# A change to a kernel

A Trainium2 kernel in raw Bass for eight cores. Each change is traced through the code before it is run; then its result is given, and at the end why.

## The inputs

The reference program's inputs, by name, type and shape, before any split over the cores:

~~~text
dense_ctx: float32 [2048, 16]
ids: int32 [2048, 32]
tbl_0: float32 [12500, 256]
tbl_1: float32 [1000, 256]
tbl_2: float32 [1250, 256]
tbl_3: float32 [12500, 256]
tbl_4: float32 [1250, 256]
tbl_5: float32 [1250, 256]
tbl_6: float32 [1000, 256]
tbl_7: float32 [12500, 256]
tbl_8: float32 [12500, 256]
tbl_9: float32 [1250, 256]
tbl_10: float32 [1250, 256]
tbl_11: float32 [1250, 256]
tbl_12: float32 [1250, 256]
tbl_13: float32 [1250, 256]
tbl_14: float32 [1250, 256]
tbl_15: float32 [1250, 256]
tbl_16: float32 [1250, 256]
tbl_17: float32 [12500, 256]
tbl_18: float32 [1000, 256]
tbl_19: float32 [1250, 256]
tbl_20: float32 [12500, 256]
tbl_21: float32 [12500, 256]
tbl_22: float32 [1250, 256]
tbl_23: float32 [1000, 256]
tbl_24: float32 [1000, 256]
tbl_25: float32 [1000, 256]
tbl_26: float32 [1250, 256]
tbl_27: float32 [1250, 256]
tbl_28: float32 [1000, 256]
tbl_29: float32 [1250, 256]
tbl_30: float32 [1250, 256]
tbl_31: float32 [1000, 256]
W_top1: float32 [512, 512]
b_top1: float32 [512]
W_top2: float32 [512, 256]
b_top2: float32 [256]
W_top3: float32 [256, 1]
~~~

## The kernel

This version passes the check below.

~~~python
from contextlib import ExitStack
import concourse.bass as bass
from concourse import mybir
P = 128
F32 = mybir.dt.float32
F32R = mybir.dt.float32r
I32 = mybir.dt.int32
U32 = mybir.dt.uint32
ALU = mybir.AluOpType
ACT = mybir.ActivationFunctionType
CORES = 8
N_FEAT = 32
DEPTH = 256
HALVES = DEPTH // P
N_DENSE = 16
TILES = 2
ROWS = TILES * P
LOOKED = (1, 6, 18, 23, 24)
N_LOOK = len(LOOKED)
GATHERED = tuple(f for f in range(N_FEAT) if f not in LOOKED)
F = len(GATHERED)
SLOTS = GATHERED + LOOKED
ROW_TILES = 8
CHUNKS = 2 * N_LOOK
CHUNK_TILES = ROW_TILES // 2
GATHERS = ROWS * F // P
UNITS = GATHERS // 2
UNIT = 2 * P
LAST_UNIT = UNITS - 1
assert UNITS * UNIT == ROWS * F
X_RING = 28
PACE = 320
STAGE_RING = 3
PART_RING = 5
ONEHOT_RING = 4
IDS_FIRST = 2
QUAD = P // N_FEAT
Q = P // QUAD
QUADS = TILES * Q
GROUP = 4
PAIR = 2 * N_FEAT
GROUPS = QUADS // GROUP
TILE_GROUPS = Q // GROUP
K_TILES = 4
B = 8
BLOCKS = ((8, 0), (16, 0), (24, 0), (24, 16))
SQUARES = (8, 24)
EARLY_BLOCKS, LATE_BLOCKS = (1, 2), (0, 3)
T_COLUMNS = (slice(16, 24), slice(24, 32), slice(0, 16))
T_PIECES = len(T_COLUMNS)
WARM_FIRST, WARM_LAST = 28, 8
LOOK_AT = {n: (2 * n, 2 * n + 1) for n in range(N_LOOK)}
DOTS_FROM = N_LOOK - 1
QUADS_A_STEP = 5
def quads_until(step):
    if step < DOTS_FROM:
        return 0
    whole = UNIT * min(step, UNITS) // F // QUAD
    return whole if step >= UNITS else min(whole, QUADS_A_STEP * (step - DOTS_FROM + 1))
def groups_until(step):
    return quads_until(step) // GROUP
FIRST_DONE = next(step for step in range(UNITS) if quads_until(step) >= Q)
STAGES = (None, None, "turn", "layer1a", "layer1b", "layer2", "layer3")
FIRST_TILE_AT = {FIRST_DONE + k: what for k, what in enumerate(STAGES)}
LAYER1_PARTS = {"layer1a": (0, 1), "layer1b": (2, 3)}
def by_dve(u):
    if u <= DOTS_FROM:
        return u in (DOTS_FROM - 2, DOTS_FROM)
    if FIRST_DONE < u <= FIRST_DONE + 2:
        return False
    return u % 2 == 0 and u != LAST_UNIT
def copied_by_dve(u):
    return sum(by_dve(v) or v == LAST_UNIT for v in range(u))
def copied_by_act(u):
    return sum(not by_dve(v) for v in range(u))
def unit_spans(u):
    spans, at = [], 0
    while at < UNIT:
        row, slot = divmod(UNIT * u + at, F)
        left = UNIT - at
        if slot or left < F:
            piece = (at, row, 1, slot, min(F - slot, left))
        else:
            piece = (at, row, left // F, 0, F)
        spans.append(piece)
        at += piece[2] * piece[4]
    return spans
def row_places():
    return [(q // Q, Q * j + q % Q) for q in range(QUADS) for j in range(QUAD)]
def operand_rows():
    def row(a, b):
        i, m = sorted((SLOTS[a], SLOTS[b]))
        return i * (2 * N_FEAT - i - 1) // 2 + (m - i - 1)
    n_pairs = N_FEAT * (N_FEAT - 1) // 2
    rows = []
    for m0, i0 in BLOCKS:
        for m in range(m0, m0 + B):
            for i in range(i0, i0 + 2 * B):
                if m == i:
                    rows.append(n_pairs + B * SQUARES.index(m0) + m - m0)
                elif m0 <= i < m:
                    rows.append(row(i - B, m - B))
                else:
                    rows.append(row(i, m))
    assert sorted(rows) == list(range(n_pairs + N_DENSE))
    return rows
def build(nc, ids, ids_looked, joined, tables, dense, w1, b1, w2, b2, w3, y):
    H1, H2 = w1.shape[2], w2.shape[2]
    M1, M2 = H1 // P, H2 // P
    TABLE_P = tables[0].shape[0]
    TABLE_SPLIT = TABLE_P // 16 * 16
    with ExitStack() as ctx:
        def sb(name, shape, dt=F32):
            return ctx.enter_context(nc.sbuf_tensor(name, shape, dt))
        def ps(name, shape):
            return ctx.enter_context(nc.psum_tensor(name, shape, F32))
        def sem(name):
            return ctx.enter_context(nc.semaphore(name))
        ids_sb = sb("ids_sb", [P, 2, GATHERS], I32)
        rows_sb = sb("rows_sb", [P, GATHERS], U32)
        X = sb("X", [P, X_RING, DEPTH])
        pace = sb("pace", [P, PACE])
        XT = sb("XT", [P, HALVES, ROWS, N_FEAT])
        ids_all = sb("ids_all", [P, N_LOOK, ROWS], I32)
        row_of = sb("row_of", [P, ROW_TILES])
        stage = [sb(f"stage{k}", [P, ROW_TILES, DEPTH]) for k in range(STAGE_RING)]
        def chunk_of(q):
            n, c = divmod(q, 2)
            return stage[n % STAGE_RING][0:TABLE_P, CHUNK_TILES * c:CHUNK_TILES * (c + 1), :]
        part_hi = [sb(f"part_hi{k}", [P, CHUNK_TILES, DEPTH], F32R) for k in range(PART_RING)]
        part_lo = [sb(f"part_lo{k}", [P, CHUNK_TILES, DEPTH], F32R) for k in range(PART_RING)]
        onehot = [sb(f"onehot{k}", [P, CHUNK_TILES, ROWS], F32R) for k in range(ONEHOT_RING)]
        Z = sb("Z", [P, N_FEAT, Q])
        T = sb("T", [P, 2, N_FEAT, N_FEAT // 2])
        TT = sb("TT", [P, K_TILES, P])
        h1 = sb("h1", [P, M1, P])
        h2 = sb("h2", [P, M2, P])
        y_sb = sb("y_sb", [1, TILES, P])
        dense_sb = sb("dense_sb", [P, TILES, N_DENSE])
        w1_sb = sb("w1_sb", [P, K_TILES, H1])
        w2_sb = sb("w2_sb", [P, M1, H2])
        w3_sb = sb("w3_sb", [P, M2])
        b1_sb = sb("b1_sb", [P, M1])
        b2_sb = sb("b2_sb", [P, M2])
        ident = sb("ident", [P, P])
        below = sb("below", [P, B, B])
        xt_ps = [ps(f"xt_ps{k}", [P, HALVES, UNIT]) for k in range(2)]
        dots_ps = [ps(f"dots_ps{k}", [P, GROUP, P]) for k in range(2)]
        def turned_rows(u, h):
            return xt_ps[h][:, 0, :] if u == LAST_UNIT else xt_ps[u % 2][:, h, :]
        banks = [ps(f"bank{k}", [P, 4, P]) for k in range(4)]
        look_ps = [[banks[2 * k + h][:, 0:2, :].rearrange("p a b -> p (a b)") for h in range(HALVES)] for k in range(2)]
        turn_banks = [banks[0:3], [xt_ps[0][:, :, :].rearrange("p h (k b) -> p (h k) b", b=P),
                                   dots_ps[0],
                                   xt_ps[1][:, :, :].rearrange("p h (k b) -> p (h k) b", b=P)]]
        TURNED_AT = {EARLY_BLOCKS[0]: (0, 0), EARLY_BLOCKS[1]: (1, 0), LATE_BLOCKS[0]: (2, 0), LATE_BLOCKS[1]: (2, 1)}
        H2_BANK = (0, 1)
        Y_BANK = 2
        WARM_BANK = 3
        ids_landed = sem("ids_landed")
        ids_all_landed = sem("ids_all_landed")
        ids_rest_landed = sem("ids_rest_landed")
        table_landed = [sem(f"table_landed{n}") for n in range(N_LOOK)]
        dense_landed = sem("dense_landed")
        w1_landed = sem("w1_landed")
        w2_landed = sem("w2_landed")
        small_landed = sem("small_landed")
        gathered = [sem(f"gathered{g}") for g in range(GATHERS)]
        paced = sem("paced")
        rows_ready = sem("rows_ready")
        row_of_ready = sem("row_of_ready")
        hi_ready = sem("hi_ready")
        lo_ready = sem("lo_ready")
        onehot_ready = sem("onehot_ready")
        looked_up = sem("looked_up")
        looked_stored = sem("looked_stored")
        ident_zeroed = sem("ident_zeroed")
        ident_ready = sem("ident_ready")
        below_ready = sem("below_ready")
        turned = sem("turned")
        xt_by_dve = sem("xt_by_dve")
        xt_by_act = sem("xt_by_act")
        dots_done = sem("dots_done")
        z_by_dve = sem("z_by_dve")
        z_by_act = sem("z_by_act")
        z_turned = sem("z_turned")
        squares_set = sem("squares_set")
        t_ready = sem("t_ready")
        c_turned = sem("c_turned")
        tt_by_dve = sem("tt_by_dve")
        tt_by_act = sem("tt_by_act")
        h1_summed = sem("h1_summed")
        h1_by_act = sem("h1_by_act")
        h1_by_dve = sem("h1_by_dve")
        h2_summed = sem("h2_summed")
        h2_by_act = sem("h2_by_act")
        h2_by_dve = sem("h2_by_dve")
        y_summed = sem("y_summed")
        y_ready = sem("y_ready")
        y_stored = sem("y_stored")
        block = ctx.enter_context(nc.Block())
        @block.sync
        def _(sp):
            def load_table(n):
                if n >= STAGE_RING:
                    sp.wait_ge(lo_ready, 2 * (n - STAGE_RING + 1))
                for rows in (slice(0, TABLE_SPLIT), slice(TABLE_SPLIT, TABLE_P)):
                    sp.dma_start(stage[n % STAGE_RING][rows, :, :], tables[n][rows, :, :]).then_inc(table_landed[n], 16)
            sp.dma_start(ids_sb[:, :, :], ids).then_inc(ids_landed, 16)
            def load_ids(n, end):
                sp.dma_start(ids_all[:, n:end, :],
                             ids_looked[:, n:end, :].broadcast_to([P, end - n, ROWS])).then_inc(ids_rest_landed if n else ids_all_landed, 16)
            load_ids(0, IDS_FIRST)
            load_table(0)
            load_ids(IDS_FIRST, N_LOOK)
            for n in range(1, N_LOOK):
                load_table(n)
            sp.dma_start(dense_sb[:, :, :], dense).then_inc(dense_landed, 16)
            sp.dma_start(w1_sb[:, :, :], w1).then_inc(w1_landed, 16)
            sp.dma_start(w2_sb[:, :, :], w2).then_inc(w2_landed, 16)
            sp.dma_start(b1_sb[:, :], b1).then_inc(small_landed, 16)
            sp.dma_start(b2_sb[:, :], b2).then_inc(small_landed, 16)
            sp.dma_start(w3_sb[:, :], w3).then_inc(small_landed, 16)
            sp.wait_ge(y_ready, TILES)
            sp.dma_start(y, y_sb[:, :, :].rearrange("o t b -> o (t b)")).then_inc(y_stored, 16)
            sp.wait_ge(y_stored, 16)
        @block.gpsimd
        def _(pool):
            pool.iota(row_of[:, :], pattern=[[1, ROW_TILES]], base=0, channel_multiplier=ROW_TILES,
                      allow_small_or_imprecise_dtypes=True).then_inc(row_of_ready, 1)
            pool.memset(ident[:, :], 0.0).then_inc(ident_zeroed, 1)
            pool.wait_ge(ident_zeroed, 1)
            pool.affine_select(out=ident[:, :], in_=ident[:, :], compare_op=ALU.not_equal, fill=1.0,
                               base=0, pattern=[[-1, P]], channel_multiplier=1).then_inc(ident_ready, 1)
            pool.memset(below[:, :, :], 1.0).then_inc(below_ready, 1)
            pool.wait_ge(below_ready, 1)
            pool.affine_select(out=below[:, :, :], in_=below[:, :, :], compare_op=ALU.is_gt, fill=0.0, base=0,
                               pattern=[[1, B], [-1, B]], channel_multiplier=0).then_inc(below_ready, 1)
            pool.wait_ge(rows_ready, 1)
            for g in range(GATHERS):
                if g > 0:
                    if g >= X_RING and g % 2 == 0:
                        pool.wait_ge(turned, (g - X_RING) // 2 + 1)
                    pool.memset(pace[:, :], 0.0).then_inc(paced, 1)
                    pool.wait_ge(paced, g)
                pool.indirect_dma_start(
                    X[:, g % X_RING, :], None, joined, bass.IndirectOffsetOnAxis(rows_sb[:, g:g + 1], 0)
                ).then_inc(gathered[g], 16)
        @block.tensor
        def _(pe):
            def wait_copied(u):
                if copied_by_dve(u):
                    pe.wait_ge(xt_by_dve, copied_by_dve(u))
                if copied_by_act(u):
                    pe.wait_ge(xt_by_act, copied_by_act(u))
            def turn_unit(u):
                if u >= 2:
                    wait_copied(u if u == LAST_UNIT else u - 1)
                for e in range(2):
                    g = 2 * u + e
                    pe.wait_ge(gathered[g], 16)
                    for h in range(HALVES):
                        last = pe.transpose(turned_rows(u, h)[:, e * P:(e + 1) * P], X[:, g % X_RING, h * P:(h + 1) * P],
                                            ident[:, :])
                last.then_inc(turned, 1)
            def keep_warm(turns):
                for _ in range(turns):
                    pe.transpose(banks[WARM_BANK][:, 0, :], ident[:, :], ident[:, :])
            def look_up(q):
                n, c = divmod(q, 2)
                pe.wait_ge(onehot_ready, q + 1)
                for part, ready in ((part_hi, hi_ready), (part_lo, lo_ready)):
                    pe.wait_ge(ready, q + 1)
                    for h in range(HALVES):
                        if c == 0 and n > 1 and part is part_hi:
                            pe.wait_ge(looked_stored, HALVES * (n - 2) + h + 1)
                        for r in range(CHUNK_TILES):
                            last = pe.matmul(look_ps[n % 2][h], part[q % PART_RING][0:TABLE_P, r, h * P:(h + 1) * P],
                                             onehot[q % ONEHOT_RING][0:TABLE_P, r, :],
                                             start=c == 0 and part is part_hi and r == 0,
                                             stop=c == 1 and part is part_lo and r == CHUNK_TILES - 1)
                        if part is part_lo:
                            last.then_inc(looked_up, 1)
            def dots(first, end):
                for q in range(first, end):
                    g, place = divmod(q, GROUP)
                    if q == 0:
                        pe.wait_ge(looked_stored, HALVES * N_LOOK)
                    if g >= 2 and place == 0:
                        pe.wait_ge(z_by_dve, g - 1)
                        pe.wait_ge(z_by_act, g - 1)
                    for h in range(HALVES):
                        for p in range(QUAD // 2):
                            rows = XT[:, h, QUAD * q + 2 * p:QUAD * q + 2 * (p + 1), :].rearrange("p b f -> p (b f)")
                            last = pe.matmul(dots_ps[g % 2][PAIR * p:PAIR * (p + 1), place, 0:PAIR], rows, rows,
                                             start=(h == 0), stop=(h == HALVES - 1))
                    if place == GROUP - 1:
                        last.then_inc(dots_done, 1)
            def turn_c(t, blocks):
                if t > 0:
                    pe.wait_ge(y_ready, t)
                for k in blocks:
                    bank, place = TURNED_AT[k]
                    m0, i0 = BLOCKS[k]
                    if k in EARLY_BLOCKS:
                        pe.wait_ge(z_turned, T_PIECES * t + EARLY_BLOCKS.index(k) + 1)
                    else:
                        pe.wait_ge(t_ready, t + 1)
                    pe.transpose(turn_banks[t][bank][:, place, :], T[:, i0 // (2 * B), m0:m0 + B, :].rearrange("p m i -> p (m i)"),
                                 ident[:, :]).then_inc(c_turned, 1)
            def layer1(t, m, blocks):
                for k in blocks:
                    if k in EARLY_BLOCKS:
                        pe.wait_ge(tt_by_act, len(EARLY_BLOCKS) * t + EARLY_BLOCKS.index(k) + 1)
                    else:
                        pe.wait_ge(tt_by_dve, t + 1)
                    last = pe.matmul(banks[m][:, m, :], w1_sb[:, k, m * P:(m + 1) * P], TT[:, k, :],
                                     start=(k == EARLY_BLOCKS[0]), stop=(k == LATE_BLOCKS[-1]))
                if LATE_BLOCKS[-1] in blocks:
                    last.then_inc(h1_summed, 1)
            def layer2(t):
                for k in range(M1):
                    if k == 0:
                        pe.wait_ge(h1_by_dve, M1 // 2 * t + 1)
                    pe.wait_ge((h1_by_act, h1_by_dve)[k % 2], M1 // 2 * t + k // 2 + 1)
                    for m in range(M2):
                        last = pe.matmul(banks[H2_BANK[m]][:, m, :], w2_sb[:, k, m * P:(m + 1) * P], h1[:, k, :],
                                         start=(k == 0), stop=(k == M1 - 1))
                        if k == M1 - 1:
                            last.then_inc(h2_summed, 1)
            def layer3(t):
                for k in range(M2):
                    pe.wait_ge((h2_by_act, h2_by_dve)[k], t + 1)
                    last = pe.matmul(banks[Y_BANK][0:1, 3, :], w3_sb[:, k:k + 1], h2[:, k, :],
                                     start=(k == 0), stop=(k == M2 - 1))
                last.then_inc(y_summed, 1)
            pe.wait_ge(ident_ready, 1)
            keep_warm(WARM_FIRST)
            for step in range(UNITS):
                for q in LOOK_AT.get(step, ()):
                    look_up(q)
                if step != LAST_UNIT:
                    turn_unit(step)
                if quads_until(step) > quads_until(step - 1):
                    wait_copied(step)
                    dots(quads_until(step - 1), quads_until(step))
                what = FIRST_TILE_AT.get(step)
                if what == "turn":
                    turn_c(0, EARLY_BLOCKS + LATE_BLOCKS)
                if what == "layer1a":
                    pe.wait_ge(w1_landed, 16)
                    pe.wait_ge(w2_landed, 16)
                    pe.wait_ge(small_landed, 48)
                for m in LAYER1_PARTS.get(what, ()):
                    layer1(0, m, EARLY_BLOCKS + LATE_BLOCKS)
                if what == "layer2":
                    layer2(0)
                if what == "layer3":
                    layer3(0)
            turn_unit(LAST_UNIT)
            wait_copied(UNITS)
            dots(quads_until(UNITS - 1), QUADS)
            keep_warm(WARM_LAST)
            turn_c(TILES - 1, EARLY_BLOCKS)
            for k in EARLY_BLOCKS:
                for m in range(M1):
                    layer1(TILES - 1, m, (k,))
                    if k == EARLY_BLOCKS[1] and m == 0:
                        turn_c(TILES - 1, LATE_BLOCKS)
            for m in range(M1):
                layer1(TILES - 1, m, LATE_BLOCKS)
            layer2(TILES - 1)
            layer3(TILES - 1)
        def copy_turned(engine_copy, u):
            for at, row, rows, slot, slots in unit_spans(u):
                done = engine_copy(XT[:, :, row:row + rows, slot:slot + slots],
                                   xt_ps[u % 2][:, :, at:at + rows * slots].rearrange("p h (b f) -> p h b f", f=slots))
            return done
        def copy_last_turned(engine_copy, h):
            for at, row, rows, slot, slots in unit_spans(LAST_UNIT):
                done = engine_copy(XT[:, h, row:row + rows, slot:slot + slots],
                                   turned_rows(LAST_UNIT, h)[:, at:at + rows * slots].rearrange("p (b f) -> p b f", f=slots))
            return done
        def copy_dots(engine_copy, g, samples):
            first = GROUP * g % Q
            for j in samples:
                lanes, own = slice(N_FEAT * j, N_FEAT * (j + 1)), slice(N_FEAT * (j % 2), N_FEAT * (j % 2 + 1))
                done = engine_copy(Z[lanes, :, first:first + GROUP].rearrange("p m q -> p q m"), dots_ps[g % 2][lanes, :, own])
            return done
        @block.vector
        def _(dve):
            def make_lo(q):
                dve.wait_ge(hi_ready, q + 1)
                for r in range(CHUNK_TILES):
                    done = dve.tensor_tensor(part_lo[q % PART_RING][0:TABLE_P, r, :], chunk_of(q)[:, r, :],
                                             part_hi[q % PART_RING][0:TABLE_P, r, :].bitcast(F32), ALU.subtract)
                done.then_inc(lo_ready, 1)
            def make_onehot(q):
                n, c = divmod(q, 2)
                if n == IDS_FIRST and c == 0:
                    dve.wait_ge(ids_rest_landed, 16)
                if q >= ONEHOT_RING:
                    dve.wait_ge(looked_up, HALVES * (q - ONEHOT_RING + 1))
                for r in range(CHUNK_TILES):
                    place = CHUNK_TILES * c + r
                    row = row_of[0:TABLE_P, place:place + 1].broadcast_to([TABLE_P, ROWS])
                    done = dve.tensor_tensor(onehot[q % ONEHOT_RING][0:TABLE_P, r, :], ids_all[0:TABLE_P, n, :], row, ALU.is_equal)
                done.then_inc(onehot_ready, 1)
            def group_dots(g):
                dve.wait_ge(dots_done, g + 1)
                copy_dots(dve.tensor_copy, g, range(0, QUAD // 2)).then_inc(z_by_dve, 1)
            def turn_z(t):
                dve.wait_ge(z_by_dve, TILE_GROUPS * (t + 1))
                dve.wait_ge(z_by_act, TILE_GROUPS * (t + 1))
                if t > 0:
                    dve.wait_ge(c_turned, K_TILES * t)
                for columns in T_COLUMNS:
                    dve.transpose(T[:, :, columns, :].rearrange("p c m i -> p m c i"), Z[:, columns, :]).then_inc(z_turned, 1)
                if t == 0:
                    dve.wait_ge(below_ready, 2)
                    dve.wait_ge(dense_landed, 16)
                dve.wait_ge(z_turned, T_PIECES * (t + 1))
                def square(m):
                    return T[:, m // (2 * B), m:m + B, m % (2 * B):m % (2 * B) + B]
                for m in SQUARES:
                    done = dve.copy_predicated(square(m), below[:, :, :].bitcast(U32), square(m - B))
                done.then_inc(squares_set, 1)
                dve.wait_ge(squares_set, t + 1)
                for s, m in enumerate(SQUARES):
                    half = T[:, m // (2 * B), :, :].rearrange("p m i -> p (m i)")
                    at = m * 2 * B + m % (2 * B)
                    diagonal = half[:, at:at + (B - 1) * (2 * B + 1) + 1:2 * B + 1]
                    done = dve.tensor_copy(diagonal, dense_sb[:, t, B * s:B * s + B])
                done.then_inc(t_ready, 1)
            def operand(t):
                dve.wait_ge(c_turned, K_TILES * (t + 1))
                dve.tensor_copy(TT[:, 0:K_TILES:3, :], turn_banks[t][2][:, 0:2, :]).then_inc(tt_by_dve, 1)
            def relu1(t, m):
                dve.wait_ge(h1_summed, M1 * t + m + 1)
                dve.tensor_scalar(h1[:, m, :], banks[m][:, m, :], b1_sb[:, m:m + 1], 0.0,
                                  ALU.add, ALU.max).then_inc(h1_by_dve, 1)
            def relu2(t):
                m = 1
                dve.wait_ge(h2_summed, M2 * t + m + 1)
                dve.tensor_scalar(h2[:, m, :], banks[H2_BANK[m]][:, m, :], b2_sb[:, m:m + 1], 0.0,
                                  ALU.add, ALU.max).then_inc(h2_by_dve, 1)
            dve.wait_ge(ids_landed, 16)
            dve.tensor_tensor(rows_sb[:, :], ids_sb[:, 0, :], ids_sb[:, 1, :], ALU.add).then_inc(rows_ready, 1)
            dve.wait_ge(row_of_ready, 1)
            dve.wait_ge(ids_all_landed, 16)
            make_onehot(0)
            make_onehot(1)
            make_lo(0)
            make_lo(1)
            for q in range(2, ONEHOT_RING):
                make_onehot(q)
                make_lo(q)
            for step in range(UNITS):
                if by_dve(step):
                    dve.wait_ge(turned, step + 1)
                    copy_turned(dve.tensor_copy, step).then_inc(xt_by_dve, 1)
                for q in LOOK_AT.get(step, ()):
                    if q + ONEHOT_RING < CHUNKS:
                        make_onehot(q + ONEHOT_RING)
                        make_lo(q + ONEHOT_RING)
                for g in range(groups_until(step - 1), groups_until(step)):
                    group_dots(g)
                    if g == TILE_GROUPS - 1:
                        turn_z(0)
                what = FIRST_TILE_AT.get(step)
                if what == "turn":
                    operand(0)
                if what == "layer1a":
                    dve.wait_ge(small_landed, 48)
                for m in LAYER1_PARTS.get(what, ()):
                    if m % 2 == 1:
                        relu1(0, m)
                if what == "layer2":
                    relu2(0)
            dve.wait_ge(turned, UNITS)
            copy_last_turned(dve.tensor_copy, 0).then_inc(xt_by_dve, 1)
            for g in range(groups_until(UNITS - 1), GROUPS):
                group_dots(g)
            turn_z(TILES - 1)
            operand(TILES - 1)
            for m in range(1, M1, 2):
                relu1(TILES - 1, m)
            relu2(TILES - 1)
        @block.scalar
        def _(act):
            def copy(dst, src):
                return act.activation(dst, src, ACT.Copy)
            def make_hi(q):
                act.wait_ge(table_landed[q // 2], 32)
                if q >= PART_RING:
                    act.wait_ge(looked_up, HALVES * (q - PART_RING + 1))
                copy(part_hi[q % PART_RING][0:TABLE_P], chunk_of(q)).then_inc(hi_ready, 1)
            def store_looked(n):
                for h in range(HALVES):
                    act.wait_ge(looked_up, HALVES * (2 * n + 1) + h + 1)
                    copy(XT[:, h, :, F + n], look_ps[n % 2][h]).then_inc(looked_stored, 1)
            def group_dots(g):
                act.wait_ge(dots_done, g + 1)
                if g == TILE_GROUPS:
                    act.wait_ge(z_turned, T_PIECES)
                copy_dots(copy, g, range(QUAD // 2, QUAD)).then_inc(z_by_act, 1)
            def operand(t):
                for e, k in enumerate(EARLY_BLOCKS):
                    act.wait_ge(c_turned, K_TILES * t + e + 1)
                    copy(TT[:, k, :], turn_banks[t][e][:, 0, :]).then_inc(tt_by_act, 1)
            def relu1(t, m):
                act.wait_ge(h1_summed, M1 * t + m + 1)
                act.activation(h1[:, m, :], banks[m][:, m, :], ACT.Relu,
                               bias=b1_sb[:, m:m + 1]).then_inc(h1_by_act, 1)
            def relu2(t):
                m = 0
                act.wait_ge(h2_summed, M2 * t + m + 1)
                act.activation(h2[:, m, :], banks[H2_BANK[m]][:, m, :], ACT.Relu,
                               bias=b2_sb[:, m:m + 1]).then_inc(h2_by_act, 1)
            def out(t):
                act.wait_ge(y_summed, t + 1)
                copy(y_sb[:, t, :], banks[Y_BANK][0:1, 3, :]).then_inc(y_ready, 1)
            for q in range(ONEHOT_RING):
                make_hi(q)
            for step in range(UNITS):
                for q in LOOK_AT.get(step, ()):
                    if q % 2 == 1:
                        store_looked(q // 2)
                if step != LAST_UNIT and not by_dve(step):
                    act.wait_ge(turned, step + 1)
                    copy_turned(copy, step).then_inc(xt_by_act, 1)
                for q in LOOK_AT.get(step, ()):
                    if q + ONEHOT_RING < CHUNKS:
                        make_hi(q + ONEHOT_RING)
                for g in range(groups_until(step - 1), groups_until(step)):
                    group_dots(g)
                what = FIRST_TILE_AT.get(step)
                if what == "turn":
                    operand(0)
                if what == "layer1a":
                    act.wait_ge(small_landed, 48)
                for m in LAYER1_PARTS.get(what, ()):
                    if m % 2 == 0:
                        relu1(0, m)
                if what == "layer2":
                    relu2(0)
                if what == "layer3":
                    out(0)
            act.wait_ge(turned, UNITS)
            copy_last_turned(copy, 1).then_inc(xt_by_act, 1)
            for g in range(groups_until(UNITS - 1), GROUPS):
                group_dots(g)
            operand(TILES - 1)
            for m in range(0, M1, 2):
                relu1(TILES - 1, m)
            relu2(TILES - 1)
            out(TILES - 1)
def kernel(**inputs):
    import numpy as np
    import concourse.bacc as bacc
    from concourse.bass_utils import run_bass_kernel_spmd
    nc = bacc.Bacc("TRN2", target_bir_lowering=False, num_devices=1)
    per_core = [{} for _ in range(CORES)]
    def given(name, parts):
        parts = [np.ascontiguousarray(a) for a in parts]
        for arrays, a in zip(per_core, parts):
            arrays[name] = a
        return nc.dram_tensor(name, parts[0].shape, mybir.dt.from_np(parts[0].dtype), kind="ExternalInput").ap()
    def same(name, a):
        return given(name, [np.ascontiguousarray(a)] * CORES)
    joined = [np.asarray(inputs[f"tbl_{f}"]) for f in GATHERED]
    before = np.cumsum([0] + [t.shape[0] for t in joined[:-1]]).astype(np.int32)
    def pairs(a):
        return a.reshape(GATHERS, P).T
    ids_in = np.asarray(inputs["ids"])
    assert ids_in.shape[0] == CORES * ROWS
    ids = ids_in[:, list(GATHERED)].reshape(CORES, ROWS, F)
    before = pairs(np.broadcast_to(before, (ROWS, F)))
    ids = given("ids", [np.stack([pairs(ids[c]), before], axis=1) for c in range(CORES)])
    ids_looked = given("ids_looked", list(ids_in[:, list(LOOKED)].reshape(CORES, ROWS, N_LOOK).transpose(0, 2, 1)[:, None]))
    joined = same("joined", np.concatenate(joined, axis=0))
    tables = [np.asarray(inputs[f"tbl_{f}"]) for f in LOOKED]
    tables = [same(f"tbl_{f}", t.reshape(-1, ROW_TILES, DEPTH)) for f, t in zip(LOOKED, tables)]
    tile, lane = np.array(row_places()).T
    dense_in = np.asarray(inputs["dense_ctx"]).reshape(CORES, ROWS, N_DENSE)
    dense = np.empty((CORES, P, TILES, N_DENSE), dense_in.dtype)
    dense[:, lane, tile] = dense_in
    dense = given("dense_ctx", list(dense))
    def by_partition(w):
        return w.reshape(-1, P, w.shape[1]).transpose(1, 0, 2)
    w1 = same("w1", by_partition(np.asarray(inputs["W_top1"])[operand_rows()]))
    b1 = same("b1", np.asarray(inputs["b_top1"]).reshape(-1, P).T)
    w2 = same("w2", by_partition(np.asarray(inputs["W_top2"])))
    b2 = same("b2", np.asarray(inputs["b_top2"]).reshape(-1, P).T)
    w3 = same("w3", np.asarray(inputs["W_top3"]).reshape(-1, P).T)
    y = nc.dram_tensor("y", (1, ROWS), F32, kind="ExternalOutput").ap()
    build(nc, ids, ids_looked, joined, tables, dense, w1, b1, w2, b2, w3, y)
    result = run_bass_kernel_spmd(nc, per_core, core_ids=list(range(CORES)))
    y = np.stack([r["y"][0] for r in result.results])
    return y[:, tile * P + lane].reshape(-1, 1)
~~~

## The check

Each version is built for the chip and then run in the instruction-level simulator with its race detector on. The run must end, and the outputs must be finite and agree with the reference within bounds. A version can fail by a data race, a semaphore race, a deadlock, NaN or inf, wrong values, a read of memory that it has not written, or a refusal by the build. The simulator fills memory that was never written with NaN and refuses most reads of bytes that still belong to an earlier tile. The race detector takes semaphore waits and drains, with what follows from them, as order. Queue order serves between TensorE's matmuls and transposes, except in the row-tile case below; on another engine it does not order a compute instruction's write after an earlier compute instruction's read, whatever the distance. It also counts as data races, when nothing orders them, two engines on one PSUM bank and 32-partition quadrant, reads included; two matmuls from different row tiles of one tiling mode into one bank and quadrant; and two Pool instructions in which different Q7 cores both read or both write the same 16 partitions, the cores being counted from each operand's start partition. A wait on an engine's compute instruction covers its earlier compute instructions. Most reads of SBUF or PSUM bytes last written under another tensor's name are refused, padding included.

## Change 1, to the kernel above

~~~diff
--- before.py
+++ after.py
@@ -28,12 +28,9 @@
 UNIT = 2 * P
 LAST_UNIT = UNITS - 1
 assert UNITS * UNIT == ROWS * F
-X_RING = 28
+X_RING = 48
 PACE = 320
-STAGE_RING = 3
-PART_RING = 5
 ONEHOT_RING = 4
-IDS_FIRST = 2
 QUAD = P // N_FEAT
 Q = P // QUAD
 QUADS = TILES * Q
@@ -49,8 +46,8 @@
 T_COLUMNS = (slice(16, 24), slice(24, 32), slice(0, 16))
 T_PIECES = len(T_COLUMNS)
 WARM_FIRST, WARM_LAST = 28, 8
-LOOK_AT = {n: (2 * n, 2 * n + 1) for n in range(N_LOOK)}
-DOTS_FROM = N_LOOK - 1
+LOOK_AT = {2 * n + 1: (2 * n, 2 * n + 1) for n in range(N_LOOK)}
+DOTS_FROM = 2 * N_LOOK - 1
 QUADS_A_STEP = 5
 def quads_until(step):
     if step < DOTS_FROM:
@@ -121,15 +118,15 @@
         X = sb("X", [P, X_RING, DEPTH])
         pace = sb("pace", [P, PACE])
         XT = sb("XT", [P, HALVES, ROWS, N_FEAT])
-        ids_all = sb("ids_all", [P, N_LOOK, ROWS], I32)
+        ids_row = sb("ids_row", [1, N_LOOK, ROWS], I32)
+        ids_f32 = sb("ids_f32", [1, N_LOOK, ROWS])
+        ones = sb("ones", [1, P])
         row_of = sb("row_of", [P, ROW_TILES])
-        stage = [sb(f"stage{k}", [P, ROW_TILES, DEPTH]) for k in range(STAGE_RING)]
+        stage = [sb(f"stage{k}", [P, ROW_TILES, DEPTH]) for k in range(N_LOOK)]
         def chunk_of(q):
             n, c = divmod(q, 2)
-            return stage[n % STAGE_RING][0:TABLE_P, CHUNK_TILES * c:CHUNK_TILES * (c + 1), :]
-        part_hi = [sb(f"part_hi{k}", [P, CHUNK_TILES, DEPTH], F32R) for k in range(PART_RING)]
-        part_lo = [sb(f"part_lo{k}", [P, CHUNK_TILES, DEPTH], F32R) for k in range(PART_RING)]
-        onehot = [sb(f"onehot{k}", [P, CHUNK_TILES, ROWS], F32R) for k in range(ONEHOT_RING)]
+            return stage[n][0:TABLE_P, CHUNK_TILES * c:CHUNK_TILES * (c + 1), :]
+        onehot = [sb(f"onehot{k}", [P, CHUNK_TILES, ROWS]) for k in range(ONEHOT_RING)]
         Z = sb("Z", [P, N_FEAT, Q])
         T = sb("T", [P, 2, N_FEAT, N_FEAT // 2])
         TT = sb("TT", [P, K_TILES, P])
@@ -157,9 +154,14 @@
         H2_BANK = (0, 1)
         Y_BANK = 2
         WARM_BANK = 3
+        ids_ps = [dots_ps[n // 2][:, 2 * (n % 2):2 * (n % 2) + 2, :] for n in range(4)] + [banks[2][:, 2:4, :]]
+        ids_ps = [ps[:, :, :].rearrange("p a b -> p (a b)") for ps in ids_ps]
+        assert N_LOOK <= len(ids_ps)
         ids_landed = sem("ids_landed")
-        ids_all_landed = sem("ids_all_landed")
-        ids_rest_landed = sem("ids_rest_landed")
+        ids_row_landed = sem("ids_row_landed")
+        ids_f32_ready = sem("ids_f32_ready")
+        ones_ready = sem("ones_ready")
+        ids_spread = sem("ids_spread")
         table_landed = [sem(f"table_landed{n}") for n in range(N_LOOK)]
         dense_landed = sem("dense_landed")
         w1_landed = sem("w1_landed")
@@ -169,8 +171,6 @@
         paced = sem("paced")
         rows_ready = sem("rows_ready")
         row_of_ready = sem("row_of_ready")
-        hi_ready = sem("hi_ready")
-        lo_ready = sem("lo_ready")
         onehot_ready = sem("onehot_ready")
         looked_up = sem("looked_up")
         looked_stored = sem("looked_stored")
@@ -202,18 +202,11 @@
         @block.sync
         def _(sp):
             def load_table(n):
-                if n >= STAGE_RING:
-                    sp.wait_ge(lo_ready, 2 * (n - STAGE_RING + 1))
                 for rows in (slice(0, TABLE_SPLIT), slice(TABLE_SPLIT, TABLE_P)):
-                    sp.dma_start(stage[n % STAGE_RING][rows, :, :], tables[n][rows, :, :]).then_inc(table_landed[n], 16)
+                    sp.dma_start(stage[n][rows, :, :], tables[n][rows, :, :]).then_inc(table_landed[n], 16)
             sp.dma_start(ids_sb[:, :, :], ids).then_inc(ids_landed, 16)
-            def load_ids(n, end):
-                sp.dma_start(ids_all[:, n:end, :],
-                             ids_looked[:, n:end, :].broadcast_to([P, end - n, ROWS])).then_inc(ids_rest_landed if n else ids_all_landed, 16)
-            load_ids(0, IDS_FIRST)
-            load_table(0)
-            load_ids(IDS_FIRST, N_LOOK)
-            for n in range(1, N_LOOK):
+            sp.dma_start(ids_row[:, :, :], ids_looked).then_inc(ids_row_landed, 16)
+            for n in range(N_LOOK):
                 load_table(n)
             sp.dma_start(dense_sb[:, :, :], dense).then_inc(dense_landed, 16)
             sp.dma_start(w1_sb[:, :, :], w1).then_inc(w1_landed, 16)
@@ -228,6 +221,7 @@
         def _(pool):
             pool.iota(row_of[:, :], pattern=[[1, ROW_TILES]], base=0, channel_multiplier=ROW_TILES,
                       allow_small_or_imprecise_dtypes=True).then_inc(row_of_ready, 1)
+            pool.memset(ones[:, :], 1.0).then_inc(ones_ready, 1)
             pool.memset(ident[:, :], 0.0).then_inc(ident_zeroed, 1)
             pool.wait_ge(ident_zeroed, 1)
             pool.affine_select(out=ident[:, :], in_=ident[:, :], compare_op=ALU.not_equal, fill=1.0,
@@ -266,21 +260,21 @@
             def keep_warm(turns):
                 for _ in range(turns):
                     pe.transpose(banks[WARM_BANK][:, 0, :], ident[:, :], ident[:, :])
+            def spread_ids(n):
+                pe.matmul(ids_ps[n], ones[:, :], ids_f32[:, n, :], start=True, stop=True).then_inc(ids_spread, 1)
             def look_up(q):
                 n, c = divmod(q, 2)
+                if c == 0:
+                    pe.wait_ge(table_landed[n], 32)
                 pe.wait_ge(onehot_ready, q + 1)
-                for part, ready in ((part_hi, hi_ready), (part_lo, lo_ready)):
-                    pe.wait_ge(ready, q + 1)
-                    for h in range(HALVES):
-                        if c == 0 and n > 1 and part is part_hi:
-                            pe.wait_ge(looked_stored, HALVES * (n - 2) + h + 1)
-                        for r in range(CHUNK_TILES):
-                            last = pe.matmul(look_ps[n % 2][h], part[q % PART_RING][0:TABLE_P, r, h * P:(h + 1) * P],
-                                             onehot[q % ONEHOT_RING][0:TABLE_P, r, :],
-                                             start=c == 0 and part is part_hi and r == 0,
-                                             stop=c == 1 and part is part_lo and r == CHUNK_TILES - 1)
-                        if part is part_lo:
-                            last.then_inc(looked_up, 1)
+                for h in range(HALVES):
+                    if c == 0 and n > 1:
+                        pe.wait_ge(looked_stored, HALVES * (n - 2) + h + 1)
+                    for r in range(CHUNK_TILES):
+                        last = pe.matmul(look_ps[n % 2][h], chunk_of(q)[:, r, h * P:(h + 1) * P],
+                                         onehot[q % ONEHOT_RING][0:TABLE_P, r, :],
+                                         start=(c == 0 and r == 0), stop=(c == 1 and r == CHUNK_TILES - 1))
+                    last.then_inc(looked_up, 1)
             def dots(first, end):
                 for q in range(first, end):
                     g, place = divmod(q, GROUP)
@@ -336,6 +330,10 @@
                 last.then_inc(y_summed, 1)
             pe.wait_ge(ident_ready, 1)
             keep_warm(WARM_FIRST)
+            pe.wait_ge(ones_ready, 1)
+            pe.wait_ge(ids_f32_ready, 1)
+            for n in range(N_LOOK):
+                spread_ids(n)
             for step in range(UNITS):
                 for q in LOOK_AT.get(step, ()):
                     look_up(q)
@@ -389,23 +387,17 @@
             return done
         @block.vector
         def _(dve):
-            def make_lo(q):
-                dve.wait_ge(hi_ready, q + 1)
-                for r in range(CHUNK_TILES):
-                    done = dve.tensor_tensor(part_lo[q % PART_RING][0:TABLE_P, r, :], chunk_of(q)[:, r, :],
-                                             part_hi[q % PART_RING][0:TABLE_P, r, :].bitcast(F32), ALU.subtract)
-                done.then_inc(lo_ready, 1)
             def make_onehot(q):
                 n, c = divmod(q, 2)
-                if n == IDS_FIRST and c == 0:
-                    dve.wait_ge(ids_rest_landed, 16)
+                if c == 0:
+                    dve.wait_ge(ids_spread, n + 1)
                 if q >= ONEHOT_RING:
                     dve.wait_ge(looked_up, HALVES * (q - ONEHOT_RING + 1))
-                for r in range(CHUNK_TILES):
-                    place = CHUNK_TILES * c + r
-                    row = row_of[0:TABLE_P, place:place + 1].broadcast_to([TABLE_P, ROWS])
-                    done = dve.tensor_tensor(onehot[q % ONEHOT_RING][0:TABLE_P, r, :], ids_all[0:TABLE_P, n, :], row, ALU.is_equal)
-                done.then_inc(onehot_ready, 1)
+                rows = row_of[0:TABLE_P, CHUNK_TILES * c:CHUNK_TILES * (c + 1)].rearrange("p (r o) -> p r o", o=1)
+                each = ids_ps[n][0:TABLE_P, :].rearrange("p (o b) -> p o b", o=1)
+                shape = [TABLE_P, CHUNK_TILES, ROWS]
+                dve.tensor_tensor(onehot[q % ONEHOT_RING][0:TABLE_P, :, :], each.broadcast_to(shape), rows.broadcast_to(shape),
+                                  ALU.is_equal).then_inc(onehot_ready, 1)
             def group_dots(g):
                 dve.wait_ge(dots_done, g + 1)
                 copy_dots(dve.tensor_copy, g, range(0, QUAD // 2)).then_inc(z_by_dve, 1)
@@ -447,14 +439,8 @@
             dve.wait_ge(ids_landed, 16)
             dve.tensor_tensor(rows_sb[:, :], ids_sb[:, 0, :], ids_sb[:, 1, :], ALU.add).then_inc(rows_ready, 1)
             dve.wait_ge(row_of_ready, 1)
-            dve.wait_ge(ids_all_landed, 16)
-            make_onehot(0)
-            make_onehot(1)
-            make_lo(0)
-            make_lo(1)
-            for q in range(2, ONEHOT_RING):
+            for q in range(ONEHOT_RING):
                 make_onehot(q)
-                make_lo(q)
             for step in range(UNITS):
                 if by_dve(step):
                     dve.wait_ge(turned, step + 1)
@@ -462,7 +448,6 @@
                 for q in LOOK_AT.get(step, ()):
                     if q + ONEHOT_RING < CHUNKS:
                         make_onehot(q + ONEHOT_RING)
-                        make_lo(q + ONEHOT_RING)
                 for g in range(groups_until(step - 1), groups_until(step)):
                     group_dots(g)
                     if g == TILE_GROUPS - 1:
@@ -490,11 +475,6 @@
         def _(act):
             def copy(dst, src):
                 return act.activation(dst, src, ACT.Copy)
-            def make_hi(q):
-                act.wait_ge(table_landed[q // 2], 32)
-                if q >= PART_RING:
-                    act.wait_ge(looked_up, HALVES * (q - PART_RING + 1))
-                copy(part_hi[q % PART_RING][0:TABLE_P], chunk_of(q)).then_inc(hi_ready, 1)
             def store_looked(n):
                 for h in range(HALVES):
                     act.wait_ge(looked_up, HALVES * (2 * n + 1) + h + 1)
@@ -520,8 +500,8 @@
             def out(t):
                 act.wait_ge(y_summed, t + 1)
                 copy(y_sb[:, t, :], banks[Y_BANK][0:1, 3, :]).then_inc(y_ready, 1)
-            for q in range(ONEHOT_RING):
-                make_hi(q)
+            act.wait_ge(ids_row_landed, 16)
+            copy(ids_f32[:, :, :], ids_row[:, :, :]).then_inc(ids_f32_ready, 1)
             for step in range(UNITS):
                 for q in LOOK_AT.get(step, ()):
                     if q % 2 == 1:
@@ -529,9 +509,6 @@
                 if step != LAST_UNIT and not by_dve(step):
                     act.wait_ge(turned, step + 1)
                     copy_turned(copy, step).then_inc(xt_by_act, 1)
-                for q in LOOK_AT.get(step, ()):
-                    if q + ONEHOT_RING < CHUNKS:
-                        make_hi(q + ONEHOT_RING)
                 for g in range(groups_until(step - 1), groups_until(step)):
                     group_dots(g)
                 what = FIRST_TILE_AT.get(step)
~~~

### Trace

1. The hunks in order.
- Constants: `X_RING` goes from 28 to 48. `STAGE_RING`, `PART_RING` and `IDS_FIRST` go.
- `LOOK_AT` moves to steps 1, 3, 5, 7, 9, and `DOTS_FROM` goes from 4 to 9.
- SBUF: `ids_all` becomes `ids_row` and `ids_f32` (one partition) plus `ones`. `stage` has five buffers, `part_hi` and `part_lo` go, and `onehot` becomes F32.
- PSUM: `ids_ps` are views in `dots_ps[0]`, `dots_ps[1]` and `banks[2]`.
- Semaphores: `ids_row_landed`, `ids_f32_ready`, `ones_ready` and `ids_spread` arrive; the `ids_all`, `ids_rest`, `hi` and `lo` ones go.
- SP: one ids load, and table loads without a wait.
- Pool: memset of `ones`.
- PE: `spread_ids`; `look_up` multiplies the stage directly.
- DVE: `make_lo` goes; `make_onehot` reads PSUM in one instruction.
- ACT: `make_hi` goes; a conversion of the ids is added.

2. Space. The large SBUF buffers per partition: X 49152, pace 1280, XT 65536, the two ids tensors 10240, ones 512, stage 40960, onehot 16384, in all 184064 bytes. For M1 = 4 and M2 = 2, as `LAYER1_PARTS` and `H2_BANK` suggest, the others are: ids_sb 432, rows_sb 216, row_of 32, Z 4096, T 4096, TT 2048, h1 2048, h2 1024, y_sb 1024, dense 128, w1 8192, w2 4096, w3 and biases 32, ident 512, below 256, in all 28232. The total is 212296. The Trainium skill's SBUF page gives about 208 KiB usable. It fits with about 500 bytes left, little enough that padding matters, but rounding the few small tensors up to 32 bytes costs under 100. PSUM gains no tensor.

3. Operands. `spread_ids` multiplies `ones[:, :]` (K=1, M=128) with `ids_f32[:, n, :]` (K=1, N=256), fp32 on both sides, into 1 KiB of one bank. That is legal. `make_onehot` has one PSUM input, `each`, and one SBUF input, `row_of`, both broadcast to [TABLE_P, 4, 256], and the output has that shape. One PSUM tensor input is allowed on DVE. The look-up operands are both F32 on partitions `0:TABLE_P`.

4. Are the new names written before they are read? `ones` is set by Pool and PE waits `ones_ready >= 1`. `ids_row` is loaded, ACT waits `ids_row_landed >= 16`, converts, and PE waits `ids_f32_ready >= 1`. Stage n is guarded by `pe.wait_ge(table_landed[n], 32)`, both halves. `row_of` is covered by `row_of_ready`. `ident` and `ones` on Pool both start at partition 0, so the cores line up, and the bytes differ.

5. Steps and rings. UNITS is 27. `quads_until(14)` is min(33, 30) = 30 and `quads_until(15)` is 35, so FIRST_DONE is 15 and the stages fall on steps 17 to 21, within 27. `turned` for g = 48 is awaited at 1 (unit 0), g = 50 at 2, g = 52 at 3: each old slot has been read. No cycle shows: `make_onehot(4)` waits `looked_up >= 2`, raised by `look_up(0)`, which needs only `onehot_ready >= 1`.

6. Start of the spread, by hand. `ids_ps[0]` is `dots_ps[0][:, 0:2, :]`, and `ids_ps[1]` is `dots_ps[0][:, 2:4, :]`. `dots_ps[0]` is [128, 4, 128] fp32, 2 KiB, one bank. PE issues `spread_ids(0)` to `spread_ids(4)` back to back, with no wait between them. DVE's `make_onehot(0)` waits `dve.wait_ge(ids_spread, n + 1)`, that is 1, and then reads columns 0 to 255 of that bank.
Is `spread_ids(1)`, which writes columns 256 to 511 of the same bank, ordered with this read? The wait for 1 covers only `spread_ids(0)`. PE waits for nothing from DVE before `spread_ids(1)`; its first `onehot_ready` wait is in `look_up(0)`, after all five spreads. So nothing orders the PE write and the DVE read on one bank, in every quadrant. The PSUM page of the Trainium skill says disjoint columns of one bank collide all the same. `make_onehot(1)` has c = 1 and no further `ids_spread` wait, so it is exposed too. This is a bank race.

7. Is the second pair the same? `ids_ps[2]` and `ids_ps[3]` share `dots_ps[1]`. `make_onehot(4)` also waits `looked_up >= 2`, from `look_up(0)`, issued after all spreads on PE; matmuls complete in order, so that wait covers `spread_ids(3)`. This pair closes.

8. Fifth view: `banks[2][:, 2:4, :]`. `look_ps[1][0]` is `banks[2]`'s first half. `make_onehot(8)` runs on DVE at step 5 after `looked_up >= 10`. PE reaches `look_up(6)` at step 7, writing `banks[2]`, with waits `onehot_ready >= 7`, `looked_stored >= 3` and the `turn_unit` waits. Through `wait_copied(5)` in `turn_unit(6)` only ACT copies are awaited, because `by_dve` is first true at unit 7. `onehot_ready >= 7` comes from step 3's `make_onehot(6)`, before `make_onehot(8)`. Nothing orders the PE write after the reads of `make_onehot(8)` and `make_onehot(9)`, so this is a second race.
A third: ACT's `store_looked(1)` reads `banks[2]`, and `look_up(4)` waits only for `looked_stored >= 1` and 2, so that read and DVE's read at step 5 are unordered as well.

9. Dots against the id views. `dots` starts at step 9, after `look_up(9)` waited `onehot_ready >= 10`, so every DVE read of `dots_ps` is over. This closes.

10. Values. Matmul into a column range with start=True clears bits of the bank, not data, so the ids in the other half survive `look_up(2)`. Nothing unwritten is read.

11. Weighing. The build should go through, narrowly on space. The earliest fault is step 6's unordered PE write and DVE read in `dots_ps[0]`, present on every schedule since no semaphore links them; step 8's follow later. No wrong value, deadlock or refusal comes ahead of it. The forecast is a data race on a PSUM bank.

Verdict before the run: it fails with a data race (chance of passing: 4 in 100).

### Result

The version failed with a data race.

~~~text
PsumBankConflict: PSUM bank conflict (core 0): DVE READ(dots_ps0) and the earlier PE WRITE(dots_ps0) both use PSUM bank 2, partitions 0-31, and nothing orders them: the earlier instruction is PE instruction #30 and engine DVE is only synchronized with PE instructions through #29.
Prior Instruction I-391 :  PE Matmult out=[dt.float32@dots_ps0_set+256:[[512, 128], [1, 256]]] in=[dt.float32@ids_f32_set+256:[[1280, 1], [1, 256]], dt.float32@ones_set:[[128, 1], [1, 128]]] start_tensor_calc=True stop_tensor_calc=True tile_size=(32, 128) tile_position=(0, 0)  update:S[ids_spread]++1
Current Instruction I-1157 : DVE TensorTensor wait:S[ids_spread]>=1 out=[dt.float32@onehot0_set:[[1024, 125], [1, 1024]]] in=[dt.float32@dots_ps0_set:[[512, 125], [0, 4], [1, 256]], dt.float32@row_of_set:[[8, 125], [1, 4], [0, 256]]] op=AluOpType.is_equal  update:S[onehot_ready]++1
~~~

## Trying a fix

Step 6 found it: PE #30 is `spread_ids(1)`, writing at `dots_ps0_set+256`, while `make_onehot(0)` waited `ids_spread>=1`, hence #29. DVE needs both spreads of a bank. Step 8's two `banks[2]` races are the same slip: the fifth view needs another bank, filled after its readers.

~~~diff
--- before.py
+++ after.py
@@ -155,5 +155,5 @@
         Y_BANK = 2
         WARM_BANK = 3
-        ids_ps = [dots_ps[n // 2][:, 2 * (n % 2):2 * (n % 2) + 2, :] for n in range(4)] + [banks[2][:, 2:4, :]]
+        ids_ps = [dots_ps[n // 2 % 2][:, 2 * (n % 2):2 * (n % 2) + 2, :] for n in range(5)]
         ids_ps = [ps[:, :, :].rearrange("p a b -> p (a b)") for ps in ids_ps]
         assert N_LOOK <= len(ids_ps)
@@ -268,4 +268,6 @@
                     pe.wait_ge(table_landed[n], 32)
                 pe.wait_ge(onehot_ready, q + 1)
+                if q == ONEHOT_RING - 1:
+                    spread_ids(N_LOOK - 1)
                 for h in range(HALVES):
                     if c == 0 and n > 1:
@@ -333,5 +335,5 @@
             pe.wait_ge(ones_ready, 1)
             pe.wait_ge(ids_f32_ready, 1)
-            for n in range(N_LOOK):
+            for n in range(N_LOOK - 1):
                 spread_ids(n)
             for step in range(UNITS):
@@ -391,5 +393,5 @@
                 n, c = divmod(q, 2)
                 if c == 0:
-                    dve.wait_ge(ids_spread, n + 1)
+                    dve.wait_ge(ids_spread, min(n + 2 - n % 2, N_LOOK))
                 if q >= ONEHOT_RING:
                     dve.wait_ge(looked_up, HALVES * (q - ONEHOT_RING + 1))
~~~

DVE now waits for 2, 2, 4, 4 and 5 spreads. The fifth goes into `dots_ps[0]` in `look_up(3)`, after `onehot_ready >= 4` ends all reads there; `make_onehot(8)` needs it only at step 5, so no cycle arises. `dots` starts after `onehot_ready >= 10`. `banks[2]` keeps only look-up traffic until the first `turn_c`. No memory is added. The remaining risk is a fault elsewhere that the first message hid, such as in the later step schedule. Chance of passing: 88 in 100.

The patched version passed the check.

The pass confirms the four edits together, not any one alone; the patched version was not run on a chip. The patch cures the fault. It gives up DVE's overlap with the second spread and the fifth spread's place before the loop. For n = 2 the higher count adds no order, since `make_onehot(4)` already waits for `looked_up`. Another place to mend is PE, which could hold `spread_ids(1)` back until DVE has read the first half.

## Why change 1 failed

The deciding rule is the check's and that of the skill's PSUM page: two engines may not touch one bank and quadrant unordered, even in disjoint columns. Before change 1 the ids came by DMA into SBUF, so no such pair existed. A run on a chip would be at risk whenever the accesses overlap: the page measures error 1004 and wrong data in colliding reads. No chip run of this kernel is shown.

The trace in hindsight. Step 6 decided it, with the exact pair and the wait value 1. Step 5 is inexact where it says that `look_up(0)` needs only `onehot_ready >= 1`: it also waits for `table_landed[0]` at 32, raised by DMAs that wait for nothing, so the finding of no cycle stands. The build went through, so space was no obstacle.

Step 8's further races in `banks[2]` also hold in the code, though the message does not show them. The patched version has neither, since id 4 no longer lies in `banks[2]`.

To carry over. When PE writes several small results into one PSUM bank for another engine to read, check that the reader's first wait covers every write into that bank, in the 32-partition quadrants that it reads, that is not itself ordered after the read, not just the write of its own columns.
